# A change to a kernel

A Trainium2 kernel in raw Bass. Each change is traced through the code before it is run; then its result is given, and at the end why.

## The inputs

From the reference program:

~~~python
kernel_name = 'mk_xattn_ffn_d1_seqx_r4_0d354f'
~~~

The reference program's inputs, by name, type and shape:

~~~text
x: float32 [4, 512, 256]
ctx_1024: float32 [4, 512, 256]
mask_Bx1x1xS2_ff0: float32 [4, 1, 1, 512]
L0_xattn_W_Q: float32 [16, 256, 64]
L0_xattn_W_K: float32 [16, 256, 64]
L0_xattn_W_V: float32 [16, 256, 64]
L0_xattn_W_O: float32 [16, 64, 256]
L0_xattn_b_Q: float32 [16, 64]
L0_xattn_b_K: float32 [16, 64]
L0_xattn_b_V: float32 [16, 64]
L0_xattn_b_O: float32 [256]
L0_ffn_shared_w1: float32 [512, 256]
L0_ffn_shared_w2: float32 [256, 512]
L0_ffn_expert_w1: float32 [8, 512, 256]
L0_ffn_expert_w2: float32 [8, 256, 512]
L0_ffn_router_w: float32 [8, 256]
L0_ffn_ln_gamma: float32 [256]
L0_ffn_ln_beta: float32 [256]
~~~

## The kernel

This version passes the check below. Parts that the changes do not touch are left out, as marked.

~~~python
from contextlib import ExitStack
import concourse.bass as bass
from concourse import mybir
F32 = mybir.dt.float32
F32R = mybir.dt.float32r
U32 = mybir.dt.uint32
I32 = mybir.dt.int32
ALU = mybir.AluOpType
ACT = mybir.ActivationFunctionType
AX = mybir.AxisListType
P = 128
B, S, D = 4, 512, 256
T = B * S
NT = T // P
KT = D // P
H, DH = 16, 64
HP = H // 2
QT = S // P
F = 512
FT = F // P
NE = 8
EPS = 1e-5
# ... lines 23 to 28 left out
S_ALL = P * QT * (QT + 1) // 2
T_UNITS = [[0], [1, 3], [2]]
T_W = [S - P * j for j in range(QT)]
T_OFF = {0: 0, 1: T_W[0], 3: T_W[0] + T_W[1], 2: T_W[0] + T_W[1] + T_W[3]}
def wait_alone(eng, s, value, passed):
    eng.wait_ge(s, value)
    eng.sem_inc(passed, 1)
def attention(nc, ap, zt):
    with ExitStack() as ctx:
        def sb(name, shape, dt=F32):
            return ctx.enter_context(nc.sbuf_tensor(name, shape, dt))
# ... lines 40 to 44 left out
def attention_seen_keys(nc, x, ctx_t, mask, wkqv, bkq_d, ident_d, zt, xh, xl, lowest, future):
    ctx = ExitStack()
    with ctx:
        def sb(name, shape, dt=F32):
            return ctx.enter_context(nc.sbuf_tensor(name, shape, dt))
        def sem(name):
            return ctx.enter_context(nc.semaphore(name))
# ... lines 52 to 54 left out
        ident = sb("ident", [P, P])
# ... lines 56 to 60 left out
        stats = sb("stats", [P, 2, QT, 6])
        mv = sb("mv", [P, 2, QT, 2])
        var_eps = sb("var_eps", [P, 2, QT])
        neg_half = sb("neg_half", [P, QT])
        rstd = sb("rstd", [P, 2, QT])
# ... lines 66 to 72 left out
        NSB = 4
        sc = sb("sc", [P, NSB, S_ALL])
        mx = sb("mx", [P, NSB, QT])
# ... lines 76 to 83 left out
        pps = ctx.enter_context(nc.psum_tensor("pps", [P, 2, 512], F32))
        SB_ = [(0, 0), (0, P), (1, 0), (2, 0)]
# ... lines 86 to 89 left out
        s_zero, s_gp, s_tab, passed = sem("s_zero"), sem("s_gp"), sem("s_tab"), sem("passed")
# ... lines 91 to 98 left out
        C = {s_wkq: 16, s_wv: 16, s_skq: 3, s_sv: 2, s_proj: 3 * B, s_hi: 4 * B, s_lo: 4 * B,
# ... lines 100 to 102 left out
        def at(turn, s, k):
            return turn * C[s] + (C[s] + k)
# ... lines 105 to 108 left out
        def split(index, last=False):
# ... lines 110 to 112 left out
        def projected(index, last=False):
# ... lines 114 to 124 left out
        def schedule(eng, step):
            for k in range(-5, 0):
                step(0, k, False)
            with eng.Fori(0, HP - 1) as hp:
                for k in range(NH):
                    step(hp, k, False)
            for k in range(NH):
                step(HP - 1, k, True)
# ... lines 133 to 152 left out
            def turn(hp, last):
                if not last:
                    sp.wait_ge(s_skq, at(hp, s_skq, C[s_skq]))
                    sp.dma_start(wraw[:, 0:2], wkqv[hp + 1, :, 0:2]).then_inc(s_wkq, 16)
                    sp.wait_ge(s_sv, at(hp, s_sv, C[s_sv]))
                    sp.dma_start(wraw[:, 2], wkqv[hp + 1, :, 2]).then_inc(s_wv, 16)
                for u in range(B):
                    sp.wait_ge(s_za, at(hp, s_za, 2 * u + 2))
                    sp.dma_start(zt[hp, :, u * S:(u + 1) * S], zz[:, u % 2]).then_inc(s_zo[u % 2], 16)
# ... lines 162 to 167 left out
        def _(pool):
# ... lines 169 to 179 left out
            def power(b):
                pool.wait_ge(s_ve, b + 1)
                pool.tensor_tensor(rstd[:, b % 2], var_eps[:, b % 2], neg_half[:], ALU.pow).then_inc(s_rstd, 1)
# ... lines 183 to 216 left out
            def step(turn, k, last_turn):
                if head(k + 2, last_turn):
                    n = k + 2
                    wait_alone(pool, s_rc, at(turn, s_rc, n + 1), passed)
                    for i in range(QT):
                        e = sc[:, n % NSB, S_OFF[i]:S_OFF[i] + S_W[i]]
                        pool.tensor_tensor(e, e, rc[:, n % NSB, i:i + 1].to_broadcast([P, S_W[i]]), ALU.mult).then_inc(s_nrm, 1)
                if not last_turn:
                    if k == 1:
                        split_kq(turn, 1)
                    if k == 4:
                        split_v(turn, 1)
            schedule(pool, step)
        @block.tensor
        def _(pe):
# ... lines 232 to 243 left out
            def project(turn, which, u, last_turn, between=None):
# ... lines 245 to 270 left out
            def scores(turn, n):
# ... lines 272 to 274 left out
                for i in range(QT):
                    bank, col = SB_[i]
# ... lines 277 to 286 left out
            def turn_probs(turn, n, units):
                if 0 in units:
                    pe.wait_ge(s_nrm, at(turn, s_nrm, 4 * n + 4))
                for m in units:
                    tiles = T_UNITS[m]
# ... lines 292 to 311 left out
            def step(turn, k, last_turn):
# ... lines 313 to 330 left out
        def _(act):
# ... lines 332 to 347 left out
            def high(turn, which, u, last_turn):
                n = unit(which, u)
                act.wait_ge(s_proj, at(turn, s_proj, projected(n, last_turn)))
                src = pps[:, n % 2, :]
# ... lines 352 to 354 left out
                elif which == Q_:
                    for s in range(2):
                        rows = slice(s * DH, (s + 1) * DH)
# ... lines 358 to 376 left out
            def z_copy(turn, n):
                u, s = n // 2, n % 2
                rows = slice(s * DH, (s + 1) * DH)
# ... lines 380 to 383 left out
            def step(turn, k, last_turn):
                if k >= 0:
                    probs_high(turn, k)
                if head(k + 2, last_turn):
                    exps(turn, k + 2)
                for which, u in step_projections(k, last_turn):
                    high(turn, which, u, last_turn)
                if k >= 0:
                    z_copy(turn, k)
            schedule(act, step)
        @block.vector
        def _(dve):
# ... lines 396 to 435 left out
            def low(turn, which, u, last_turn):
                n = unit(which, u)
                src = pps[:, n % 2, :]
# ... lines 439 to 442 left out
                elif which == Q_:
                    for s in range(2):
                        rows = slice(s * DH, (s + 1) * DH)
# ... lines 446 to 459 left out
            def masked_max(turn, n):
# ... lines 461 to 463 left out
                for i in range(QT):
                    bank, col = SB_[i]
# ... lines 466 to 470 left out
            def negate_max(turn, n):
                dve.wait_ge(s_max, at(turn, s_max, 4 * n + 4))
                dve.tensor_scalar(nm[:, n % NSB, :], mx[:, n % NSB, :], -SCALE, None, ALU.mult).then_inc(s_nm, 1)
                u = (n // 2) % B
                dve.wait_ge(s_low, at(turn, s_low, n))
                dve.tensor_tensor(lowest[:, u], lowest[:, u], mx[:, n % NSB, :], ALU.min).then_inc(s_low, 1)
            def reciprocal(turn, n):
                dve.wait_ge(s_exp, at(turn, s_exp, 4 * n + 4))
                dve.reciprocal(rc[:, n % NSB, :], rs[:, n % NSB, :]).then_inc(s_rc, 1)
            def probs_low(turn, n, m):
# ... lines 481 to 483 left out
                dve.tensor_tensor(pl[:, n % 2, o:o + w], tps[:, g % 2, 0:w], ph[:, n % 2, o:o + w].bitcast(F32),
                                  ALU.subtract).then_inc(s_pl, 1)
            def z_add(turn, n):
                u, s = n // 2, n % 2
                rows = slice(s * DH, (s + 1) * DH)
                dve.wait_ge(s_zc, at(turn, s_zc, n + 1))
                dve.tensor_tensor(zz[rows, u % 2, :], zps[DH:P, :], zz[rows, u % 2, :], ALU.add).then_inc(s_za, 1)
            def step(turn, k, last_turn):
# ... lines 492 to 512 left out
def attention_all_keys(nc, ap, zt, xh, xl, lowest, future):
    ctx = ExitStack()
    with ctx:
        def sb(name, shape, dt=F32):
            return ctx.enter_context(nc.sbuf_tensor(name, shape, dt))
        def sem(name):
            return ctx.enter_context(nc.semaphore(name))
        ident, ones = sb("ident_a", [P, P]), sb("ones_a", [P, P])
# ... lines 521 to 531 left out
        sc = sb("sc_a", [P, S])
        mx, nm, rs, rc = (sb(n, [P, 1]) for n in ("mx_a", "nm_a", "rs_a", "rc_a"))
        pt = sb("pt", [P, QT, P])
        zz = sb("zz_a", [P, S])
        pps = ctx.enter_context(nc.psum_tensor("pps_a", [P, 3, S], F32))
# ... lines 537 to 541 left out
        a_in, a_gp, a_near, a_count, a_again, passed = (sem(n) for n in (
            "a_in", "a_gp", "a_near", "a_count", "a_again", "a_passed"))
        a_ld, a_kqv, a_copy, a_vt, a_sc, a_vec, a_nm, a_exp, a_p, a_pt, a_ptc, a_z, a_out = (sem(n) for n in (
            "a_ld", "a_kqv", "a_copy", "a_vt", "a_sc", "a_vec", "a_nm", "a_exp", "a_p", "a_pt", "a_ptc", "a_z", "a_out"))
        UNITS = [(s, i) for s in range(2) for i in range(QT)]
        C = {a_ld: 48, a_kqv: 1, a_copy: 3, a_vt: 1, a_sc: 8, a_vec: 63, a_nm: 8, a_exp: 8, a_p: 8, a_pt: 8, a_ptc: 8,
             a_z: 8, a_out: 16}
        block = ctx.enter_context(nc.Block())
        def loops(eng, turn):
            eng.wait_ge(a_again, 1)
# ... lines 552 to 557 left out
        def _(sp):
            sp.dma_start(ident[:], ap["ident"]).then_inc(a_in, 16)
            sp.dma_start(bias[:], ap["bkq"]).then_inc(a_in, 16)
            def turn(hp, b, at):
                sp.wait_ge(a_out, at(a_out, 0))
                sp.dma_start(w[:], ap["wkqv"][hp]).then_inc(a_ld, 16)
                sp.dma_start(mask[:], ap["mask"][b]).then_inc(a_ld, 16)
                sp.dma_start(c[:], ap["ctx_t"].rearrange("p k (b n) -> b p k n", b=B)[b]).then_inc(a_ld, 16)
                sp.wait_ge(a_z, at(a_z, 8))
                sp.wait_ge(a_vec, at(a_vec, C[a_vec]))
                sp.dma_start(zt.rearrange("h p (b n) -> h b p n", b=B)[hp, b], zz[:]).then_inc(a_out, 16)
# ... lines 569 to 581 left out
        def _(pe):
# ... lines 583 to 585 left out
            def turn(hp, b, at):
# ... lines 587 to 598 left out
                for g, (s, i) in enumerate(UNITS):
                    rows = slice(s * DH, (s + 1) * DH)
                    pe.wait_ge(a_z, at(a_z, g))
                    pe.matmul(sps[:], kqv[rows, 1, i * P:(i + 1) * P], kqv[rows, 0, :], start=True, stop=True).then_inc(a_sc, 1)
# ... lines 603 to 612 left out
        def _(act):
            def turn(hp, b, at):
                for g in range(len(UNITS)):
                    act.wait_ge(a_nm, at(a_nm, g + 1))
                    act.activation(sc[:], sc[:], ACT.Exp, bias=nm[:], scale=SCALE, accum_out=rs[:]).then_inc(a_exp, 1)
            loops(act, turn)
        @block.vector
        def _(dve):
            dve.memset(ones[:], 1.0).then_inc(a_near, 1)
            dve.scalar_tensor_tensor(out=near[:], in0=lowest[:], scalar=-W8 * FAR_BELOW, in1=future[:],
                                     op0=ALU.add, op1=ALU.is_lt).then_inc(a_near, 1)
            dve.wait_ge(a_near, 2)
            dve.tensor_reduce(nears[:], near[:].rearrange("p b i -> p (b i)"), AX.X, ALU.add).then_inc(a_near, 1)
# ... lines 626 to 631 left out
            def turn(hp, b, at):
                done = [0]
                def link(ins):
                    done[0] += 1
                    ins.then_inc(a_vec, 1)
                    dve.wait_ge(a_vec, at(a_vec, done[0]))
# ... lines 638 to 642 left out
                for which in (0, 1):
                    dve.tensor_scalar(kqv[:, which, :], pps[:, which, :], bias[:, bass.ds(hp, 1), which], None, ALU.add).then_inc(a_copy, 1)
# ... lines 645 to 647 left out
                for g, (s, i) in enumerate(UNITS):
# ... lines 649 to 658 left out
                    dve.tensor_scalar(nm[:], mx[:], -SCALE, None, ALU.mult).then_inc(a_nm, 1)
                    dve.wait_ge(a_exp, at(a_exp, g + 1))
                    link(dve.reciprocal(rc[:], rs[:]))
                    dve.tensor_scalar(sc[:], sc[:], rc[:], None, ALU.mult).then_inc(a_p, 1)
                    dve.wait_ge(a_pt, at(a_pt, g + 1))
                    dve.tensor_copy(pt[:], tps[:]).then_inc(a_ptc, 1)
                    dve.wait_ge(a_z, at(a_z, g + 1))
                    link(dve.tensor_copy(zz[s * DH:(s + 1) * DH, diag], zps[s * DH:(s + 1) * DH, :]))
                assert done[0] == C[a_vec], done
# ... lines 668 to 673 stand in the diff
            return ctx.enter_context(nc.sbuf_tensor(name, shape, dt))
        keep = {
            "x2": sb("x2", [P, NT, D]),
            "h": sb("h", [P, NT, D]),
            "slot": sb("slot", [P, NT], U32),
            "prob": sb("prob", [P, NT]),
            "expert": sb("expert", [P, NA], I32),
            "ident": sb("ident2", [P, P]),
            "t1": sb("t1", [P, NE + 1, KT, F], F32R),
            "t2": sb("t2", [P, NE + 1, FT, D], F32R),
            "s1": sb("s1", [P, NE + 1, F]),
            "s2": sb("s2", [P, NE + 1, D]),
# ... lines 686 to 688 left out
def route(nc, ap, zt, rows_in, x2, h, slot, prob, expert, ident, t1, t2, s1, s2):
    ctx = ExitStack()
    with ctx:
        def sb(name, shape, dt=F32):
            return ctx.enter_context(nc.sbuf_tensor(name, shape, dt))
        def sem(name):
            return ctx.enter_context(nc.semaphore(name))
        wo = sb("wo", [P, HP, D])
        rows = sb("rows", [P, 3, D])
        wr = sb("wr", [P, KT, NE])
        bv = sb("bv", [P, HP])
        bvw = sb("bvw", [P, HP, P])
# ... lines 701 to 709 stand in the diff
        rstd = sb("rstd2", [P, QT])
        neg_half = sb("neg_half2", [P, QT])
        numbers = sb("numbers", [P, NA])
        before = sb("before", [P, P])
# ... lines 714 to 719 left out
        ends = sb("ends", [P, 2, NE])
        first = sb("first", [P, NE])
        pos = sb("pos", [P, NT, NE])
        fslot = sb("fslot", [P, NT])
# ... lines 724 to 775 stand in the diff
                pool.sem_inc(s, c)
            pool.memset(zero[:], 0.0).then_inc(r_gp, 1)
            pool.memset(neg_half[:], -0.5).then_inc(r_gp, 1)
            pool.memset(ones[:], 1.0).then_inc(r_gp, 1)
            pool.iota(numbers[:], pattern=[[1, NA]], base=0, channel_multiplier=0,
                      allow_small_or_imprecise_dtypes=True).then_inc(r_gp, 1)
            pool.wait_ge(r_gp, 4)
            pool.affine_select(out=before[:], in_=ones[:], compare_op=ALU.is_gt, fill=0.0, base=0,
# ... lines 784 to 794 stand in the diff
                pool.tensor_tensor(hb, hb, rows[:, 1:2, :].to_broadcast([P, QT, D]), ALU.mult).then_inc(r_hg, 1)
                pool.wait_ge(r_hx, at(b, r_hx, 0))
# ... lines 797 to 837 stand in the diff
            pe.wait_ge(r_bv, 1)
            for g in range(HP):
                last = pe.matmul(wps[:, 1, 0:D], bvw[:, g, :], wo[:, g, :], start=(g == 0), stop=(g == HP - 1))
            last.then_inc(r_bo, 1)
# ... lines 842 to 850 stand in the diff
                pe.wait_ge(r_add, at(b, r_add, 4 * k + 4))
                pe.matmul(wps[:, 0, :], ones[:], wsum[:, k % 2, 0:F], start=True, stop=True)
                pe.matmul(wps[:, 1, 0:D], ones[:], wsum[:, k % 2, F:], start=True, stop=True).then_inc(r_sum, 1)
            def logits(b):
                pe.wait_ge(r_h, at(b, r_h, 1))
                pe.wait_ge(r_hc, at(b, r_hc, 0))
                for kt in range(KT):
                    for t in range(QT):
                        last = pe.transpose(hps[:, kt, t * P:(t + 1) * P], hx[:, t, kt * P:(kt + 1) * P], ident[:])
                last.then_inc(r_ht, 1)
                pe.wait_ge(r_hc, at(b, r_hc, 1))
                pe.wait_ge(r_e, at(b, r_e, 0))
                for t in range(QT):
# ... lines 864 to 877 stand in the diff
            pe.matmul(cps[:, 0], before[:], hot[:], start=True, stop=True)
# ... lines 879 to 946 stand in the diff
                dve.wait_ge(r_sum, at(b, r_sum, k + 1))
# ... lines 948 to 959 stand in the diff
                    done[0] += 1
                    ins.then_inc(r_link, 1)
                    dve.wait_ge(r_link, at(b, r_link, done[0]))
                def wide(v):
                    return v.rearrange("p (t o) -> p t o", o=1).to_broadcast([P, QT, NE])
                m, e, below, cand = (small[:, n] for n in range(4))
# ... lines 966 to 973 stand in the diff
                link(dve.reciprocal(pr, es))
                link(dve.tensor_tensor(prob[:].rearrange("p (b t) -> p b t", b=B)[:, b], pr, em, ALU.mult))
                link(dve.tensor_tensor(below, e, wide(em), ALU.is_lt))
                link(dve.scalar_tensor_tensor(out=cand, in0=below, scalar=float(NE), in1=iota, op0=ALU.mult, op1=ALU.add))
# ... lines 978 to 990 stand in the diff
            def link(ins):
                done[0] += 1
                ins.then_inc(r_tail, 1)
                dve.wait_ge(r_tail, done[0])
            rank, total = cps[:, 0], cps[:, 1]
            link(dve.tensor_copy(count[:, 0], total))
            src, dst = 0, 1
            for k in (1, 2, 4, 8):
                link(dve.tensor_copy(count[:, dst, 0:k], count[:, src, 0:k]))
                link(dve.tensor_tensor(count[:, dst, k:], count[:, src, k:], count[:, src, 0:NT - k], ALU.add))
                src, dst = dst, src
# ... lines 1002 to 1013 left out
            link(dve.tensor_tensor(first[:], ends[:, a], first[:], ALU.subtract))
            link(dve.tensor_tensor(pos[:], count[:, src], total, ALU.subtract))
            link(dve.tensor_tensor(pos[:], pos[:], rank, ALU.add))
            link(dve.scalar_tensor_tensor(out=pos[:], in0=first[:].rearrange("p (o n) -> p o n", o=1).to_broadcast([P, NT, NE]),
# ... lines 1018 to 1030 stand in the diff
    with ctx:
        def sb(name, shape, dt=F32):
            return ctx.enter_context(nc.sbuf_tensor(name, shape, dt))
        def ps(name):
            return ctx.enter_context(nc.psum_tensor(name, [P, 2, 512], F32))
        def sem(name):
            return ctx.enter_context(nc.semaphore(name))
        hb = sb("hb", [P, 2, D])
        hh, hl = sb("hh", [P, 2, KT, P], F32R), sb("hl", [P, 2, KT, P], F32R)
        zf = sb("zf", [P, 2, F])
# ... lines 1041 to 1059 stand in the diff
            if not isinstance(j, int) or 2 * j + m >= 0:
                eng.wait_ge(s, j * 2 + (m + 1))
        def after_dma(eng, s, n):
            j, m = n
            if not isinstance(j, int) or 2 * j + m >= 0:
                eng.wait_ge(s[m % 2], j * 16 + 16 * (m // 2 + 1))
        def there(n):
            j, m = n
            return not isinstance(j, int) or 0 <= 2 * j + m < NA
        def number(n):
            return n[0] * 2 + n[1]
        def schedule(eng, step):
            def at(m):
                return lambda k: (0, m + k)
            for m in LEAD:
                step(at(m))
            with eng.Fori(0, BODY) as j:
                for m in (LEAD.stop, LEAD.stop + 1):
                    step(lambda k, m=m: (j, m + k))
            for m in (NA - 2, NA - 1, NA):
                step(at(m))
        block = ctx.enter_context(nc.Block())
        @block.sync
        def _(sp):
# ... lines 1084 to 1089 stand in the diff
                step(lambda k, m=m: (0, m + k))
# ... lines 1091 to 1121 stand in the diff
                return pe.value_load(expert[0:1, bass.ds(number(n), 1)], min_val=0, max_val=NE)
            def step(i):
                n = i(2)
                if there(n):
# ... lines 1126 to 1151 left out
                if there(n):
# ... lines 1153 to 1157 left out
                    for v, j in parts:
                        last = pe.matmul(yps[:, k, 0:D], v[:, k, j, :], t2[:, bass.ds(e, 1), j, :].rearrange("p o n -> p (o n)"),
                                         start=((v, j) == parts[0]), stop=((v, j) == parts[-1]))
                    last.then_inc(f_y, 1)
            schedule(pe, step)
# ... lines 1163 to 1168 stand in the diff
                    after(act, f_ht, n)
                    after(act, f_f, i(0))
                    act.activation(hh[:, k].rearrange("p t n -> p (t n)"), hps[:, k, 0:D], ACT.Copy).then_inc(f_hh, 1)
                n = i(0)
# ... lines 1173 to 1176 left out
                    act.activation(gh[:, k].rearrange("p t n -> p (t n)"), gps[:, k, :], ACT.Copy).then_inc(f_gh, 1)
                n = i(1)
                if there(n):
                    k = n[1] % 2
# ... lines 1181 to 1187 stand in the diff
                return dve.value_load(expert[0:1, bass.ds(number(n), 1)], min_val=0, max_val=NE)
            def step(i):
                n = i(2)
                if there(n):
                    k = n[1] % 2
                    after(dve, f_hh, n)
                    dve.tensor_tensor(hl[:, k].rearrange("p t n -> p (t n)"), hps[:, k, 0:D],
                                      hh[:, k].bitcast(F32).rearrange("p t n -> p (t n)"), ALU.subtract).then_inc(f_hl, 1)
                n = i(1)
                if there(n):
# ... lines 1198 to 1201 left out
                    dve.tensor_tensor(zf[:, k], fps[:, k, :], s1[:, bass.ds(e, 1), :].rearrange("p o n -> p (o n)"), ALU.mult).then_inc(f_z, 1)
                n = i(0)
                if there(n):
                    k = n[1] % 2
                    after(dve, f_gh, n)
                    dve.tensor_tensor(gl[:, k].rearrange("p t n -> p (t n)"), gps[:, k, :],
                                      gh[:, k].bitcast(F32).rearrange("p t n -> p (t n)"), ALU.subtract).then_inc(f_gl, 1)
                n = i(-1)
                if there(n):
                    k = n[1] % 2
                    e = block_expert(n)
                    after(dve, f_y, n)
# ... lines 1214 to 1225 stand in the diff
    import concourse.bacc as _bacc
    from concourse import mybir as _mybir
    from concourse.bass_utils import run_bass_kernel_spmd as _run
    a = {k: _np.asarray(v) for k, v in inputs.items()}
# ... lines 1230 to 1254 left out
    rows_in, rows_out = (nc.dram_tensor(n, (NA * P, D), _mybir.dt.float32, kind="Internal").ap() for n in ("rows_in", "rows_out"))
# ... lines 1256 to 1258 left out
~~~

## The check

Each version is built for the chip and then run in the instruction-level simulator with its race detector on. The run must end, and the outputs must be finite and agree with the reference within bounds. A version can fail by a data race, a semaphore race, a deadlock, NaN or inf, wrong values, a read of memory that it has not written, or a refusal by the build. The simulator fills memory that was never written with NaN and refuses most reads of bytes that still belong to an earlier tile.

## Change 1, to the kernel above

~~~diff
--- before.py
+++ after.py
@@ -668,6 +668,7 @@
             loops(dve, turn)
 NB = NT + NE - 1
 NA = NT + NB
+NS = NT // 2
 def feed_forward(nc, ap, zt, rows_in, rows_out, out):
     with ExitStack() as ctx:
         def sb(name, shape, dt=F32):
@@ -701,9 +702,10 @@
         zs = sb("zs", [P, 2, HP, P])
         hx = sb("hx", [P, QT, D])
         hs = sb("hs", [P, KT, S])
-        ww = sb("ww", [P, 2, KT * F + FT * D])
-        wa = sb("wa", [P, 2, KT * F + FT * D])
+        ww = sb("ww", [P, 3, KT * F + FT * D])
+        wa = sb("wa", [P, KT * F + FT * D])
         wsum = sb("wsum", [P, 2, F + D])
+        over = sb("over", [P, F + D])
         stats = sb("stats2", [P, QT, 6])
         mv = sb("mv2", [P, QT, 2])
         ve = sb("ve2", [P, QT])
@@ -724,52 +726,65 @@
         ended = sb("ended", [P, NB, NE])
         fexp = sb("fexp", [P, NB])
         zero = sb("zero", [P, D])
-        ops = ctx.enter_context(nc.psum_tensor("ops", [P, 2, 512], F32))
+        NO = 3
+        ops = ctx.enter_context(nc.psum_tensor("ops", [P, NO, 512], F32))
         hps = ctx.enter_context(nc.psum_tensor("hps", [P, 2, 512], F32))
         wps = ctx.enter_context(nc.psum_tensor("wps", [P, 2, 512], F32))
-        rps = ctx.enter_context(nc.psum_tensor("rps", [P, QT, NE], F32))
-        cps = ctx.enter_context(nc.psum_tensor("cps", [P, 2, NT, NE], F32))
+        last_ps = ctx.enter_context(nc.psum_tensor("last_ps", [P, 512], F32))
+        rps = last_ps[:, 0:QT * NE].rearrange("p (t e) -> p t e", t=QT)
+        cps = last_ps[:, 256:512].rearrange("p (a t e) -> p a t e", a=2, t=NT)
         r_in, r_gp, r_x, r_bv, r_bo, r_xb, passed, r_fill = (sem(n) for n in (
             "r_in", "r_gp", "r_x", "r_bv", "r_bo", "r_xb", "r_passed", "r_fill"))
         r_z = [sem("r_z0"), sem("r_z1")]
-        r_w = [sem(f"r_w{k}") for k in range(2)]
-        r_abs, r_sgn, r_add, r_sum, r_size, r_big, r_t = (sem(n) for n in (
-            "r_abs", "r_sgn", "r_add", "r_sum", "r_size", "r_big", "r_t"))
+        r_w = [sem(f"r_w{k}") for k in range(3)]
+        r_abs, r_add, r_sum, r_size, r_over, r_div, r_round, r_t = (sem(n) for n in (
+            "r_abs", "r_add", "r_sum", "r_size", "r_over", "r_div", "r_round", "r_t"))
         r_o, r_res, r_dve, r_link, r_ve, r_pow, r_n2, r_hg, r_h, r_ht, r_hc, r_log, r_e, r_ez = (sem(n) for n in (
             "r_o", "r_res", "r_dve", "r_link", "r_ve", "r_pow", "r_n2", "r_hg", "r_h", "r_ht", "r_hc", "r_log", "r_e", "r_ez"))
-        r_hot, r_cnt, r_tail, r_rows, r_sct, r_hx = sem("r_hot"), sem("r_cnt"), sem("r_tail"), sem("r_rows"), sem("r_sct"), sem("r_hx")
-        NNORM, NSOFT = 5 * QT, 8
-        C = {r_z[0]: 32, r_z[1]: 32, r_o: QT, r_res: QT, r_dve: NNORM, r_link: NSOFT, r_ve: 2, r_pow: 2, r_n2: 1, r_hg: 1,
+        r_hot, r_cnt, r_tail, r_rows, r_hx = sem("r_hot"), sem("r_cnt"), sem("r_tail"), sem("r_rows"), sem("r_hx")
+        NNORM, NSOFT = 2 * QT, 8
+        C = {r_z[0]: 32, r_z[1]: 32, r_o: QT, r_xb: 1, r_res: QT, r_dve: NNORM, r_link: NSOFT, r_ve: 1, r_pow: 1, r_n2: 1, r_hg: 1,
              r_h: 1, r_ht: 1, r_hc: 1, r_hx: 1, r_log: 1, r_e: 1, r_ez: 1,
-             r_w[0]: 32, r_w[1]: 16, r_abs: 3, r_sgn: 3, r_add: 12, r_sum: 3, r_size: 6, r_big: 6, r_t: 6}
+             r_w[0]: 16, r_w[1]: 16, r_w[2]: 16, r_abs: 3, r_add: 12, r_sum: 3, r_size: 6, r_over: 6, r_div: 6, r_round: 3, r_t: 3}
         WK = 3
         TURNS = (NE + 1) // WK
         assert TURNS * WK == NE + 1 and TURNS == B - 1
         W1 = KT * F
         def at(turn, s, k):
             return turn * C[s] + (C[s] + k)
-        def wait_reuse(eng, turn, k):
-            eng.wait_ge(r_t, at(turn, r_t, (0, -2, 2)[k]))
+        def bank(t):
+            return t % NO
+        def turns(eng, turn):
+            with eng.Fori(0, TURNS - 1) as b:
+                turn(b, True)
+            turn(TURNS - 1, False)
         block = ctx.enter_context(nc.Block())
         @block.sync
         def _(sp):
-            for d, s in ((ident, "ident"), (wo, "wo"), (rows, "rows"), (wr, "wr"), (bv, "bv")):
+            for d, s in ((wo, "wo"), (bv, "bv"), (rows, "rows"), (ident, "ident"), (wr, "wr")):
                 sp.dma_start(d[:], ap[s]).then_inc(r_in, 16)
             sp.dma_start(x2[:], ap["x"].rearrange("(t p) d -> p t d", p=P)).then_inc(r_x, 16)
-            def heads_out(b):
+            def heads_out(b, tiles=range(QT)):
                 zv = zt.rearrange("h p (b t q) -> b t p h q", b=B, q=P)
-                for t in range(QT):
+                for t in tiles:
                     sp.wait_ge(r_o, at(b, r_o, t - 1))
                     sp.dma_start(zs[:, t % 2], zv[b, t]).then_inc(r_z[t % 2], 16)
-            heads_out(0)
+            def weights(b):
+                for k in range(WK):
+                    sp.wait_ge(r_t, at(b, r_t, k - 2))
+                    sp.dma_start(ww[:, k], ap["w"][b * WK + k]).then_inc(r_w[k], 16)
+            def turn(b, more):
+                heads_out(b + 1)
+                if more:
+                    weights(b + 1)
+            heads_out(0, (0, 1))
+            weights(0)
+            heads_out(0, (2, 3))
             sp.wait_ge(r_gp, 1)
-            sp.dma_start(rows_in[T:].rearrange("(n p) d -> p n d", p=P),
+            sp.dma_start(rows_in[NS * P:(NS + NB) * P].rearrange("(n p) d -> p n d", p=P),
                          zero[:].rearrange("p (o d) -> p o d", o=1).to_broadcast([P, NB, D])).then_inc(r_fill, 16)
-            with sp.Fori(0, B - 1) as b:
-                for k in range(WK):
-                    wait_reuse(sp, b, k)
-                    sp.dma_start(ww[:, k % 2], ap["w"][b * WK + k]).then_inc(r_w[k % 2], 16)
-                heads_out(b + 1)
+            turns(sp, turn)
+            sp.wait_ge(r_fill, 16)
         @block.gpsimd
         def _(pool):
             for s, c in C.items():
@@ -784,11 +799,12 @@
                                pattern=[[1, P]], channel_multiplier=-1).then_inc(r_gp, 1)
             pool.wait_ge(r_x, 16)
             pool.wait_ge(r_bv, 2)
-            pool.tensor_tensor(x2[:], x2[:], rows[:, 0:1, :].to_broadcast([P, NT, D]), ALU.add).then_inc(r_xb, 1)
-            def powers(b):
-                for k in range(2):
-                    pool.wait_ge(r_ve, at(b, r_ve, k + 1))
-                    pool.tensor_tensor(rstd[:], ve[:], neg_half[:], ALU.pow).then_inc(r_pow, 1)
+            def add_bias(b):
+                xb = x2[:].rearrange("p (b t) d -> p b t d", b=B)[:, b]
+                pool.tensor_tensor(xb, xb, rows[:, 0:1, :].to_broadcast([P, QT, D]), ALU.add).then_inc(r_xb, 1)
+            def power(b):
+                pool.wait_ge(r_ve, at(b, r_ve, 1))
+                pool.tensor_tensor(rstd[:], ve[:], neg_half[:], ALU.pow).then_inc(r_pow, 1)
             def scale_shift(b):
                 hb = h[:].rearrange("p (b t) d -> p b t d", b=B)[:, b]
                 wait_alone(pool, r_n2, at(b, r_n2, 1), passed)
@@ -797,41 +813,28 @@
                 wait_alone(pool, r_hg, at(b, r_hg, 1), passed)
                 pool.tensor_tensor(hx[:], hb, rows[:, 2:3, :].to_broadcast([P, QT, D]), ALU.add).then_inc(r_h, 1)
             def size_sums(b, k):
-                a1 = wa[:, k % 2, 0:W1].rearrange("p (t n) -> p t n", t=KT)
-                a2 = wa[:, k % 2, W1:].rearrange("p (t n) -> p t n", t=FT)
-                pool.wait_ge(r_sum, at(b, r_sum, k - 1 if k != 1 else -1))
+                a1 = wa[:, 0:W1].rearrange("p (t n) -> p t n", t=KT)
+                a2 = wa[:, W1:].rearrange("p (t n) -> p t n", t=FT)
+                pool.wait_ge(r_sum, at(b, r_sum, (0, -1, 1)[k]))
                 wait_alone(pool, r_abs, at(b, r_abs, k + 1), passed)
                 pool.tensor_tensor(wsum[:, k % 2, 0:F], a1[:, 0], a1[:, 1], ALU.add).then_inc(r_add, 1)
                 pool.tensor_tensor(wsum[:, k % 2, F:], a2[:, 0], a2[:, 1], ALU.add).then_inc(r_add, 1)
                 for j in range(2, FT):
                     wait_alone(pool, r_add, at(b, r_add, 4 * k + j), passed)
                     pool.tensor_tensor(wsum[:, k % 2, F:], wsum[:, k % 2, F:], a2[:, j], ALU.add).then_inc(r_add, 1)
-            def ternary(b, k):
-                pool.wait_ge(r_sgn, at(b, r_sgn, k + 1))
-                wait_alone(pool, r_big, at(b, r_big, 2 * k + 2), passed)
-                e = b * WK + k
-                pool.tensor_tensor(t1[:, bass.ds(e, 1)].rearrange("p o t n -> p (o t n)"), wa[:, k % 2, 0:W1], ww[:, k % 2, 0:W1],
-                                   ALU.mult).then_inc(r_t, 1)
-                pool.tensor_tensor(t2[:, bass.ds(e, 1)].rearrange("p o t n -> p (o t n)"), wa[:, k % 2, W1:], ww[:, k % 2, W1:],
-                                   ALU.mult).then_inc(r_t, 1)
-            powers(0)
+            def turn(b, more):
+                add_bias(b + 1)
+                if more:
+                    for k in range(WK):
+                        size_sums(b + 1, k)
+                power(b + 1)
+                scale_shift(b + 1)
+            add_bias(0)
+            for k in range(WK):
+                size_sums(0, k)
+            power(0)
             scale_shift(0)
-            with pool.Fori(0, B - 1) as b:
-                size_sums(b, 0)
-                size_sums(b, 1)
-                ternary(b, 0)
-                size_sums(b, 2)
-                ternary(b, 1)
-                powers(b + 1)
-                ternary(b, 2)
-                scale_shift(b + 1)
-            pool.wait_ge(r_fill, 16)
-            pool.wait_ge(r_rows, 16 * B)
-            pool.wait_ge(r_hx, at(B - 1, r_hx, 1))
-            pool.wait_ge(r_tail, TAIL)
-            for t in range(NT):
-                pool.indirect_dma_start(rows_in, bass.IndirectOffsetOnAxis(ap=slot[:, t:t + 1], axis=0), h[:, t, :], None).then_inc(r_sct, 16)
-            pool.wait_ge(r_sct, 16 * NT)
+            turns(pool, turn)
         @block.tensor
         def _(pe):
             pe.wait_ge(r_in, 80)
@@ -842,9 +845,9 @@
             def project(b):
                 for t in range(QT):
                     pe.wait_ge(r_z[t % 2], at(b, r_z[t % 2], 16 * (t // 2 + 1)))
-                    pe.wait_ge(r_res, at(b, r_res, t - 1))
+                    pe.wait_ge(r_res, at(b, r_res, max(t - NO + 1, 0)))
                     for g in range(HP):
-                        last = pe.matmul(ops[:, t % 2, 0:D], zs[:, t % 2, g, :], wo[:, g, :], start=(g == 0), stop=(g == HP - 1))
+                        last = pe.matmul(ops[:, bank(t), 0:D], zs[:, t % 2, g, :], wo[:, g, :], start=(g == 0), stop=(g == HP - 1))
                     last.then_inc(r_o, 1)
             def sizes(b, k):
                 pe.wait_ge(r_size, at(b, r_size, 2 * k))
@@ -864,14 +867,17 @@
                     for kt in range(KT):
                         last = pe.matmul(rps[:, t, :], hs[:, kt, t * P:(t + 1) * P], wr[:, kt, :], start=(kt == 0), stop=(kt == 1))
                 last.then_inc(r_log, 1)
+            def turn(b, more):
+                project(b + 1)
+                logits(b)
+                if more:
+                    for k in range(WK):
+                        sizes(b + 1, k)
             pe.wait_ge(r_gp, 3)
             project(0)
-            with pe.Fori(0, B - 1) as b:
-                sizes(b, 0)
-                sizes(b, 1)
-                project(b + 1)
-                sizes(b, 2)
-                logits(b)
+            for k in range(WK):
+                sizes(0, k)
+            turns(pe, turn)
             logits(B - 1)
             pe.wait_ge(r_hot, B)
             pe.wait_ge(r_gp, 5)
@@ -879,68 +885,56 @@
             pe.matmul(cps[:, 1], ones[:], hot[:], start=True, stop=True).then_inc(r_cnt, 1)
         @block.scalar
         def _(act):
-            def weights(b, k):
-                act.wait_ge(r_w[k % 2], at(b, r_w[k % 2], 16 * (k // 2 + 1)))
-                act.activation(wa[:, k % 2], ww[:, k % 2], ACT.Abs).then_inc(r_abs, 1)
-                act.wait_ge(r_abs, at(b, r_abs, k + 1))
-                act.activation(ww[:, k % 2], ww[:, k % 2], ACT.Sign).then_inc(r_sgn, 1)
-            def router(b):
+            def sizes(b, k):
+                act.wait_ge(r_w[k], at(b, r_w[k], 16))
+                act.wait_ge(r_add, at(b, r_add, 4 * k))
+                act.activation(wa[:], ww[:, k], ACT.Abs).then_inc(r_abs, 1)
+            def router(b, loop_half=False):
                 act.wait_ge(r_ht, at(b, r_ht, 1))
                 act.wait_ge(r_log, at(b, r_log, 0))
                 act.activation(hs[:], hps[:], ACT.Copy).then_inc(r_hc, 1)
                 act.activation(h[:].rearrange("p (b t) d -> p b t d", b=B)[:, b], hx[:], ACT.Copy).then_inc(r_hx, 1)
                 wait_alone(act, r_hx, at(b, r_hx, 1), passed)
-                act.dma_start(rows_in[0:T].rearrange("(b t p) d -> b p t d", b=B, p=P)[b],
+                at_row = b * S if loop_half else (NB * P + b * S)
+                act.dma_start(rows_in[bass.ds(at_row, S)].rearrange("(t p) d -> p t d", p=P),
                               h[:].rearrange("p (b t) d -> p b t d", b=B)[:, b]).then_inc(r_rows, 16)
                 act.wait_ge(r_e, at(b, r_e, 1))
                 act.activation(small[:, 1], small[:, 0], ACT.Exp).then_inc(r_ez, 1)
-            with act.Fori(0, B - 1) as b:
-                for k in range(WK):
-                    weights(b, k)
-                router(b)
+            def turn(b, more):
+                if more:
+                    for k in range(WK):
+                        sizes(b + 1, k)
+                router(b, more)
+            for k in range(WK):
+                sizes(0, k)
+            turns(act, turn)
             router(B - 1)
+            act.wait_ge(r_rows, 16 * B)
         @block.vector
         def _(dve):
             dve.wait_ge(r_in, 80)
             dve.tensor_copy(bvw[:], bv[:].rearrange("p (h o) -> p h o", o=1).to_broadcast([P, HP, P])).then_inc(r_bv, 1)
             dve.wait_ge(r_bo, 1)
             dve.tensor_tensor(rows[:, 0, :], rows[:, 0, :], wps[:, 1, 0:D], ALU.add).then_inc(r_bv, 1)
-            dve.wait_ge(r_xb, 1)
+            def tile(v, b, t):
+                return v[:, bass.ds(b * QT + t, 1), :].rearrange("p o d -> p (o d)")
+            def residual(b, t):
+                dve.wait_ge(r_xb, at(b, r_xb, 1))
+                dve.wait_ge(r_o, at(b, r_o, t + 1))
+                dve.tensor_tensor(tile(x2, b, t), ops[:, bank(t), 0:D], tile(x2, b, t), ALU.add).then_inc(r_res, 1)
             def norms(b):
-                done = [0]
-                def link(ins):
-                    done[0] += 1
-                    ins.then_inc(r_dve, 1)
-                    dve.wait_ge(r_dve, at(b, r_dve, done[0]))
-                def tile(v, t):
-                    return v[:, bass.ds(b * QT + t, 1), :].rearrange("p o d -> p (o d)")
-                def norm(src, k):
-                    for t in range(QT):
-                        dve.bn_stats(stats[:, t, :], tile(src, t)).then_inc(r_dve, 1)
-                    done[0] += QT
-                    wait_alone(dve, r_dve, at(b, r_dve, done[0]), passed)
-                    for t in range(QT):
-                        dve.bn_aggr(mv[:, t, :], stats[:, t, :]).then_inc(r_dve, 1)
-                    done[0] += QT
-                    wait_alone(dve, r_dve, at(b, r_dve, done[0]), passed)
-                    dve.tensor_scalar(ve[:], mv[:, :, 1], EPS, None, ALU.add).then_inc(r_ve, 1)
-                    dve.wait_ge(r_pow, at(b, r_pow, k + 1))
-                    for t in range(QT):
-                        last = dve.tensor_scalar(tile(h, t), tile(src, t), mv[:, t, 0:1], rstd[:, t:t + 1], ALU.subtract, ALU.mult)
-                        if k == 0:
-                            last.then_inc(r_dve, 1)
-                    if k == 0:
-                        done[0] += QT
-                        wait_alone(dve, r_dve, at(b, r_dve, done[0]), passed)
-                    else:
-                        last.then_inc(r_n2, 1)
+                wait_alone(dve, r_res, at(b, r_res, QT), passed)
                 for t in range(QT):
-                    dve.wait_ge(r_o, at(b, r_o, t + 1))
-                    dve.tensor_tensor(tile(x2, t), ops[:, t % 2, 0:D], tile(x2, t), ALU.add).then_inc(r_res, 1)
-                wait_alone(dve, r_res, at(b, r_res, QT), passed)
-                norm(x2, 0)
-                norm(h, 1)
-                assert done[0] == C[r_dve], done
+                    dve.bn_stats(stats[:, t, :], tile(x2, b, t)).then_inc(r_dve, 1)
+                wait_alone(dve, r_dve, at(b, r_dve, QT), passed)
+                for t in range(QT):
+                    dve.bn_aggr(mv[:, t, :], stats[:, t, :]).then_inc(r_dve, 1)
+                dve.wait_ge(r_dve, at(b, r_dve, 2 * QT))
+                dve.tensor_scalar(ve[:], mv[:, :, 1], 1.0 + EPS, EPS * EPS, ALU.mult, ALU.add).then_inc(r_ve, 1)
+                dve.wait_ge(r_pow, at(b, r_pow, 1))
+                for t in range(QT):
+                    last = dve.tensor_scalar(tile(h, b, t), tile(x2, b, t), mv[:, t, 0:1], rstd[:, t:t + 1], ALU.subtract, ALU.mult)
+                last.then_inc(r_n2, 1)
             def weights(b, k):
                 e = bass.ds(b * WK + k, 1)
                 sc1, sc2 = s1[:, e, :].rearrange("p o n -> p (o n)"), s2[:, e, :].rearrange("p o n -> p (o n)")
@@ -948,12 +942,17 @@
                 dve.tensor_scalar(sc1, wps[:, 0, :], 1.0 / D, 1e-5, ALU.mult, ALU.max).then_inc(r_size, 1)
                 dve.tensor_scalar(sc2, wps[:, 1, 0:D], 1.0 / F, 1e-5, ALU.mult, ALU.max).then_inc(r_size, 1)
                 dve.wait_ge(r_size, at(b, r_size, 2 * k + 2))
-                a1 = wa[:, k % 2, 0:W1].rearrange("p (t n) -> p t n", t=KT)
-                a2 = wa[:, k % 2, W1:].rearrange("p (t n) -> p t n", t=FT)
-                dve.scalar_tensor_tensor(out=a1, in0=a1, scalar=2.0, in1=s1[:, e, :].to_broadcast([P, KT, F]),
-                                         op0=ALU.mult, op1=ALU.is_gt).then_inc(r_big, 1)
-                dve.scalar_tensor_tensor(out=a2, in0=a2, scalar=2.0, in1=s2[:, e, :].to_broadcast([P, FT, D]),
-                                         op0=ALU.mult, op1=ALU.is_gt).then_inc(r_big, 1)
+                dve.reciprocal(over[:, 0:F], sc1).then_inc(r_over, 1)
+                dve.reciprocal(over[:, F:], sc2).then_inc(r_over, 1)
+                dve.wait_ge(r_over, at(b, r_over, 2 * k + 2))
+                for first, size, tiles, sc in ((0, W1, KT, over[:, 0:F]), (W1, FT * D, FT, over[:, F:])):
+                    wv = ww[:, k, first:first + size].rearrange("p (t n) -> p t n", t=tiles)
+                    dve.tensor_tensor(wv, wv, sc.rearrange("p (o n) -> p o n", o=1).to_broadcast([P, tiles, size // tiles]), ALU.mult).then_inc(r_div, 1)
+                dve.wait_ge(r_div, at(b, r_div, 2 * k + 2))
+                dve.tensor_scalar(ww[:, k], ww[:, k], ROUND, ROUND, ALU.add, ALU.subtract).then_inc(r_round, 1)
+                dve.wait_ge(r_round, at(b, r_round, k + 1))
+                dve.tensor_scalar(t1[:, e].rearrange("p o t n -> p (o t n)"), ww[:, k, 0:W1], 1.0, -1.0, ALU.min, ALU.max)
+                dve.tensor_scalar(t2[:, e].rearrange("p o t n -> p (o t n)"), ww[:, k, W1:], 1.0, -1.0, ALU.min, ALU.max).then_inc(r_t, 1)
             def softmax(b):
                 done = [0]
                 def link(ins):
@@ -966,8 +965,8 @@
                 mx, em, es, ix, pr = (tiny[:, n] for n in range(5))
                 iota = numbers[:, 0:NE].rearrange("p (o n) -> p o n", o=1).to_broadcast([P, QT, NE])
                 dve.wait_ge(r_log, at(b, r_log, 1))
-                link(dve.tensor_reduce(mx, rps[:], AX.X, ALU.max))
-                dve.tensor_tensor(m, rps[:], wide(mx), ALU.subtract).then_inc(r_e, 1)
+                link(dve.tensor_reduce(mx, rps, AX.X, ALU.max))
+                dve.tensor_tensor(m, rps, wide(mx), ALU.subtract).then_inc(r_e, 1)
                 dve.wait_ge(r_ez, at(b, r_ez, 1))
                 link(dve.tensor_reduce(em, e, AX.X, ALU.max))
                 link(dve.tensor_reduce(es, e, AX.X, ALU.add))
@@ -978,13 +977,20 @@
                 link(dve.tensor_reduce(ix, cand, AX.X, ALU.min))
                 dve.tensor_tensor(hot[:].rearrange("p (b t) e -> p b t e", b=B)[:, b], iota, wide(ix), ALU.is_equal).then_inc(r_hot, 1)
                 assert done[0] == C[r_link], done
+            def turn(b, more):
+                weights(b, 0)
+                residual(b + 1, 0)
+                weights(b, 1)
+                residual(b + 1, 1)
+                residual(b + 1, 2)
+                weights(b, 2)
+                residual(b + 1, 3)
+                norms(b + 1)
+                softmax(b)
+            for t in range(QT):
+                residual(0, t)
             norms(0)
-            with dve.Fori(0, B - 1) as b:
-                weights(b, 0)
-                weights(b, 1)
-                norms(b + 1)
-                weights(b, 2)
-                softmax(b)
+            turns(dve, turn)
             softmax(B - 1)
             dve.wait_ge(r_cnt, 1)
             done = [0]
@@ -1018,13 +1024,14 @@
                                           scalar=float(P), in1=pos[:], op0=ALU.mult, op1=ALU.add))
             link(dve.tensor_tensor(pos[:], pos[:], hot[:], ALU.mult))
             link(dve.tensor_reduce(fslot[:], pos[:], AX.X, ALU.add))
-            link(dve.tensor_scalar(slot[:], fslot[:], float(T), None, ALU.add))
+            link(dve.tensor_scalar(slot[:], fslot[:], float(NS * P), None, ALU.add))
             link(dve.tensor_tensor(ended[:], numbers[:, 0:NB].rearrange("p (n o) -> p n o", o=1).to_broadcast([P, NB, NE]),
                                    end.to_broadcast([P, NB, NE]), ALU.is_ge))
             link(dve.tensor_reduce(fexp[:], ended[:], AX.X, ALU.add))
-            link(dve.tensor_scalar(expert[:, NT:NA], fexp[:], 1.0, float(NE), ALU.add, ALU.min))
-            link(dve.tensor_scalar(expert[:, 0:NT], numbers[:, 0:NT], 0.0, None, ALU.mult))
+            link(dve.tensor_scalar(expert[:], numbers[:], 0.0, None, ALU.mult))
+            link(dve.tensor_scalar(expert[:, NS:NS + NB], fexp[:], 1.0, float(NE), ALU.add, ALU.min))
             assert done[0] == TAIL, done[0]
+ROUND = 1.5 * 2.0 ** 23
 TAIL = 29
 def run_experts(nc, rows_in, rows_out, out, x2, h, slot, prob, expert, ident, t1, t2, s1, s2):
     ctx = ExitStack()
@@ -1041,19 +1048,18 @@
         gf = sb("gf", [P, 2, F])
         gh, gl = sb("gh", [P, 2, FT, P], F32R), sb("gl", [P, 2, FT, P], F32R)
         yb = sb("yb", [P, 2, D])
-        GB = 4
-        ysh = sb("ysh", [P, GB, D])
-        yrt = sb("yrt", [P, GB, D])
+        ysh = sb("ysh", [P, NT, D])
+        yrt = sb("yrt", [P, NT, D])
         hps, fps, gps, yps = ps("hps3"), ps("fps"), ps("gps"), ps("yps")
         f_ld = [sem("f_ld0"), sem("f_ld1")]
         f_st = [sem("f_st0"), sem("f_st1")]
         f_ht, f_hh, f_hl, f_f, f_z, f_silu, f_gt, f_gh, f_gl, f_y, f_yb, passed = (sem(n) for n in (
             "f_ht", "f_hh", "f_hl", "f_f", "f_z", "f_silu", "f_gt", "f_gh", "f_gl", "f_y", "f_yb", "f_passed"))
-        f_sh = [sem(f"f_sh{k}") for k in range(GB)]
-        f_rt = [sem(f"f_rt{k}") for k in range(GB)]
+        f_sh = [sem(f"f_sh{k}") for k in range(3)]
+        f_rt, f_sct = sem("f_rt"), sem("f_sct")
         f_mid, f_sum, f_out = sem("f_mid"), sem("f_sum"), sem("f_out")
-        LEAD = range(-4, 3)
-        BODY = (NA - 5) // 2
+        LEAD = range(-4, NS - 3)
+        BODY = (NA - 2 - LEAD.stop) // 2
         assert LEAD.stop + 2 * BODY == NA - 2
         def after(eng, s, n):
             j, m = n
@@ -1084,6 +1090,8 @@
             def step(i):
                 n = i(4)
                 if there(n):
+                    if isinstance(n[0], int) and n[1] == NS:
+                        sp.wait_ge(f_sct, 16 * NT)
                     after(sp, f_ht, i(2))
                     sp.dma_start(hb[:, n[1] % 2], rows_in.rearrange("(n p) d -> n p d", p=P)[number(n)]).then_inc(f_ld[n[1] % 2], 16)
             for m in LEAD:
@@ -1091,31 +1099,28 @@
             with sp.Fori(0, BODY - 1) as j:
                 for m in (LEAD.stop, LEAD.stop + 1):
                     step(lambda k, m=m: (j, m + k))
-            sh = rows_out.rearrange("(t p) d -> t p d", p=P)
-            for s in range(2):
-                sp.wait_ge(f_st[s], 16 * ((NA + 1 - s) // 2))
-            for t in range(NT):
-                if t >= GB:
-                    sp.wait_ge(f_mid, t - GB + 1)
-                sp.dma_start(ysh[:, t % GB], sh[t]).then_inc(f_sh[t % GB], 16)
+            sh = rows_out.rearrange("(t p) d -> p t d", p=P)
+            for n in (NS - 2, NS - 1):
+                sp.wait_ge(f_st[n % 2], 16 * (n // 2 + 1))
+            sp.dma_start(ysh[:, 0:NS], sh[:, 0:NS]).then_inc(f_sh[0], 16)
+            for t in range(NS, NT):
+                n = NB + t
+                sp.wait_ge(f_st[n % 2], 16 * (n // 2 + 1))
+                sp.dma_start(ysh[:, t], sh[:, n]).then_inc(f_sh[1 + t % 2], 16)
             for t in range(NT):
                 sp.wait_ge(f_sum, t + 1)
                 sp.dma_start(out.rearrange("(t p) d -> t p d", p=P)[t], x2[:, t, :]).then_inc(f_out, 16)
             sp.wait_ge(f_out, 16 * NT)
         @block.gpsimd
         def _(pool):
-            def step(i):
-                n = i(-1)
-                if there(n):
-                    after(pool, f_yb, n)
-                    pool.dma_start(rows_out.rearrange("(n p) d -> n p d", p=P)[number(n)], yb[:, n[1] % 2]).then_inc(f_st[n[1] % 2], 16)
-            schedule(pool, step)
-            for s in range(2):
-                pool.wait_ge(f_st[s], 16 * ((NA + 1 - s) // 2))
             for t in range(NT):
-                if t >= GB:
-                    pool.wait_ge(f_sum, t - GB + 1)
-                pool.indirect_dma_start(yrt[:, t % GB, :], None, rows_out, bass.IndirectOffsetOnAxis(ap=slot[:, t:t + 1], axis=0)).then_inc(f_rt[t % GB], 16)
+                pool.indirect_dma_start(rows_in, bass.IndirectOffsetOnAxis(ap=slot[:, t:t + 1], axis=0), h[:, t, :], None).then_inc(f_sct, 16)
+            for n in (NS + NB - 2, NS + NB - 1):
+                pool.wait_ge(f_st[n % 2], 16 * (n // 2 + 1))
+            for t in range(NT):
+                pool.indirect_dma_start(yrt[:, t, :], None, rows_out, bass.IndirectOffsetOnAxis(ap=slot[:, t:t + 1], axis=0)).then_inc(f_rt, 16)
+            pool.wait_ge(f_sh[0], 16)
+            pool.tensor_tensor(x2[:, 0:NS], x2[:, 0:NS], ysh[:, 0:NS], ALU.add).then_inc(f_mid, 1)
         @block.tensor
         def _(pe):
             def block_expert(n):
@@ -1163,6 +1168,9 @@
         @block.scalar
         def _(act):
             def step(i):
+                n = i(-2)
+                if there(n):
+                    store(n)
                 n = i(2)
                 if there(n):
                     k = n[1] % 2
@@ -1181,7 +1189,11 @@
                     after(act, f_z, n)
                     after(act, f_gt, i(-1))
                     act.activation(gf[:, k], zf[:, k], ACT.Silu).then_inc(f_silu, 1)
+            def store(n):
+                after(act, f_yb, n)
+                act.dma_start(rows_out.rearrange("(n p) d -> n p d", p=P)[number(n)], yb[:, n[1] % 2]).then_inc(f_st[n[1] % 2], 16)
             schedule(act, step)
+            store((0, NA - 1))
         @block.vector
         def _(dve):
             def block_expert(n):
@@ -1214,12 +1226,15 @@
                     after_dma(dve, f_st, i(-3))
                     dve.tensor_tensor(yb[:, k], yps[:, k, 0:D], s2[:, bass.ds(e, 1), :].rearrange("p o n -> p (o n)"), ALU.mult).then_inc(f_yb, 1)
             schedule(dve, step)
+            dve.wait_ge(f_rt, 16 * NT)
             for t in range(NT):
-                dve.wait_ge(f_sh[t % GB], 16 * (t // GB + 1))
-                dve.tensor_tensor(x2[:, t, :], x2[:, t, :], ysh[:, t % GB], ALU.add).then_inc(f_mid, 1)
-                dve.wait_ge(f_mid, t + 1)
-                dve.wait_ge(f_rt[t % GB], 16 * (t // GB + 1))
-                dve.scalar_tensor_tensor(out=x2[:, t, :], in0=yrt[:, t % GB], scalar=prob[:, t:t + 1], in1=x2[:, t, :],
+                if t < NS:
+                    dve.wait_ge(f_mid, 1)
+                else:
+                    dve.wait_ge(f_sh[1 + t % 2], 16 * ((t - NS) // 2 + 1))
+                    dve.tensor_tensor(x2[:, t, :], x2[:, t, :], ysh[:, t], ALU.add).then_inc(f_mid, 1)
+                    dve.wait_ge(f_mid, t - NS + 2)
+                dve.scalar_tensor_tensor(out=x2[:, t, :], in0=yrt[:, t], scalar=prob[:, t:t + 1], in1=x2[:, t, :],
                                          op0=ALU.mult, op1=ALU.add).then_inc(f_sum, 1)
 def kernel(**inputs):
     import numpy as _np
~~~

### Trace

1. The hunks in order, with NT=16, NB=23, NA=39, NS=8, WK=3, TURNS=3.
   - `NS` is added.
   - `ww` goes from 2 to 3 slots and `wa` from 2 to 1; `over` [P,768] is new.
   - `ops` gets 3 banks; `rps` and `cps` become views of one bank, `last_ps`.
   - Semaphores: `r_w` becomes three; `r_sgn`, `r_big`, `r_sct` go; `r_over`, `r_div`, `r_round` come; `r_xb` joins `C`; counts in `C` change.
   - SP order and the `rows_in` layout change.
   - Pool: bias per quarter, one power per turn, `ternary` and the scatter leave.
   - PE: `turn` is project(b+1), logits(b), sizes(b+1,0..2).
   - ACT: `sizes` with Abs only; `router` takes its row from `at_row`.
   - DVE: `residual` is split out, one norm replaces two, and `weights` divides, rounds and clamps.
   - `slot` and `expert` are renumbered.
   - Experts: the scatter is on Pool, stores are on ACT, `ysh` and `yrt` have 16 tiles, and the final sums are split.

2. PSUM. `ops` 3 + `hps` 2 + `wps` 2 + `last_ps` 1 = 8 banks, all that exist. `rps` takes columns 0 to 31 and `cps` 256 to 511. The `cps` matmuls have `start=True` in the bank of `rps`, so could they meet a live read? PE waits `r_hot` for B, and DVE increments it after its last read of `rps`. The skill page "PSUM" says that `first_mm` clears bits and not data, so nothing pending is lost.

3. The `ops` ring. `bank(t)` gives 0,1,2,0. For t=3 PE waits `at(b, r_res, 1)`, which is residual t=0 of that turn. For t=0 of the next turn the wait is `at(b, r_res, 0)`, all four earlier residuals. Reuse is ordered.

4. The `ww` ring. SP waits `at(b, r_t, k-2)`, without the base 3b+k-2. The last use of slot k is weights(b-1,k), which makes the count 3(b-1)+k+1, the same number. For b=0, k=2 the value is 3, met by Pool's initial `sem_inc`. For `wa`, ACT waits `r_add` at 4k, so all adds of the previous unit are done. Closed.

5. Counts per turn in `C`: `r_dve` 4+4=8; `r_ve`, `r_pow`, `r_xb` 1; `r_size`, `r_over`, `r_div` 6; `r_round`, `r_t` 3; `r_add` 12. All match.

6. Arithmetic. Two norms in a row give (x-m)/sqrt(v(1+EPS)+EPS²); the new `ve` is that expression. `ROUND` is 1.5·2^23, so adding and subtracting it rounds to an integer in fp32, and the clamp gives -1, 0 or 1. A reciprocal product can differ from the old comparison only very near one half. `ROUND` is a module name set before the call.

7. Does the startup make progress? PE issues `project(0)`, then sizes(0,0), sizes(0,1), sizes(0,2), and only then `turns`, whose first act is `project(1)`. Pool runs add_bias(0) and three `size_sums`. For k=2 it needs `at(0, r_sum, 1)`, that is sizes(0,0) only, which PE reaches after `project(0)`. Pool then runs power(0) and scale_shift(0). DVE finishes residual(0,0..3) and norms(0). No block up to here.

8. DVE enters turn 0: `weights(b, 0)`, `residual(b + 1, 0)`, `weights(b, 1)`. weights(0,0) waits for `r_sum` of unit 0, which has come, and raises `r_size` from its base 6 to 8. PE's sizes(0,1) waits `at(0, r_size, 2)` = 8 and proceeds.

9. PE is now at sizes(0,2), whose first line is `pe.wait_ge(r_size, at(b, r_size, 2 * k))`, so it needs 6+4=10. The only printed increments past the base are the two `tensor_scalar` instructions in DVE's `weights`. The value is 8 until weights(0,1) runs.

10. DVE, before weights(0,1), is in residual(1,0). It waits `at(1, r_xb, 1)` = 3, which Pool reaches with add_bias(1). Then comes `dve.wait_ge(r_o, at(b, r_o, t + 1))` with b=1, t=0: 4+4+1=9. `project(0)` gave 4 on top of the base 4, so `r_o` is 8. The ninth comes from `project(1)`, t=0, which stands behind sizes(0,2) in PE's stream.

11. Can anything break the circle? Both waits are plain program-order waits, and no other engine increments `r_size` or `r_o` after the initial `sem_inc`. The old order was sizes 0, sizes 1, `project(b+1)`, sizes 2 on PE against weights 0, weights 1, norms on DVE. There weights(b,1) came before any wait on `project(b+1)`. The new DVE order inserts a wait for it while PE has moved it behind sizes(b,2). The cycle is PE on `r_size` ≥ 10 and DVE on `r_o` ≥ 9, on every schedule.

12. SBUF space, since the total is near the limit. Kept tensors: `x2` and `h` 32768, `t1` and `t2` 73728, `s1` and `s2` 27648, the small ones 796, together 134940. Printed route tensors: `wo` 8192, `rows` 3072, `wr` and `bv` 96, `bvw` 4096, `zs` 8192, `hx` and `hs` 8192, `ww` and `wa` 32768, `wsum` 6144, `over` 3072, the rest 3368, together 77192. The sum is 212132 against about 208 KiB (212992), by the skill page "SBUF". Six lines are left out here. `ones`, `small`, `tiny`, `hot` and `count` are used but their shapes are unseen; by their use they would add about 2640 bytes. That would pass 212992 by 1780, but the page's figure is approximate and the builder's setting is in left-out lines. This is a real risk of a refusal, not settled by printed lines.

13. The `rows_in` layout. ACT writes rows b·512 for b=0,1, then 23·128+1024 = block 31 for b=2 and block 35 for b=3. Zero fill covers blocks 8 to 30, and `slot` starts at NS·P. The regions are disjoint and agree with `expert[:, NS:NS+NB]`. SP waits `r_fill` and ACT waits `r_rows` for 64 before the route part ends.

14. Expert loop. LEAD is range(-4,5), BODY is (39-2-5)//2=16, and 5+32=37=NA-2, so the assertion holds. In `step` SP waits `f_sct` at n=8; with i(4) that is m=4, the last LEAD step, so the static test is reached. ACT stores n=i(-2), and the last call `store((0, NA-1))` covers block 38. The m=NA step covers 37. For `ysh`, t=8..15 read blocks 31..38 after their `f_st`. These close.

15. Weighing. The cycle in steps 9 and 10 is complete in printed lines and certain once the kernel runs. The space excess of step 12 would come earlier if real, but rests on unseen shapes and an approximate limit. The forecast is that PE stands at sizes(0,2) and DVE at residual(1,0), and the run does not end.

Verdict before the run: it deadlocks (chance of passing: 3 in 100).

### Result

The version was refused by the build.

~~~text
AssertionError: ran out of SBUF while allocating tensor ends (dt.float32[128, 2, 8]); need 64B, have 0B (base=229344, top=229344)
  line 1271, in kernel: feed_forward(nc, ap, zt, rows_in, rows_out, out)
  line 688, in feed_forward: route(nc, ap, zt, rows_in, **keep)
  line 722, in route: ends = sb("ends", [P, 2, NE])
  line 694, in sb: return ctx.enter_context(nc.sbuf_tensor(name, shape, dt))
~~~

## Trying a fix

Step 12 raised this fault: `ends` needs 64 B and has 0 B at 229344, with 2464 B more printed behind it. `over`, 3072 B, is the addition; `bvw` is idle after `r_bo`. Steps 9 and 10's circle stands too, and `f_sh` loads two tiles apart share a semaphore unordered.

~~~diff
--- before.py
+++ after.py
@@ -706,5 +706,5 @@
         wa = sb("wa", [P, KT * F + FT * D])
         wsum = sb("wsum", [P, 2, F + D])
-        over = sb("over", [P, F + D])
+        over = bvw[:, 0:(F + D) // P, :].rearrange("p h n -> p (h n)")
         stats = sb("stats2", [P, QT, 6])
         mv = sb("mv2", [P, QT, 2])
@@ -980,6 +980,6 @@
             def turn(b, more):
                 weights(b, 0)
+                weights(b, 1)
                 residual(b + 1, 0)
-                weights(b, 1)
                 residual(b + 1, 1)
                 residual(b + 1, 2)
@@ -1107,4 +1107,6 @@
                 n = NB + t
                 sp.wait_ge(f_st[n % 2], 16 * (n // 2 + 1))
+                if t >= NS + 2:
+                    sp.wait_ge(f_sh[1 + t % 2], 16 * ((t - NS) // 2))
                 sp.dma_start(ysh[:, t], sh[:, n]).then_inc(f_sh[1 + t % 2], 16)
             for t in range(NT):
~~~

Removing 3072 B covers the 2528 B from `ends` on, leaving 544. DVE writes the shared bytes only after `r_bo`, when PE has read `bvw`. `weights(b, 1)` now frees sizes(b,2) before DVE needs `project(b + 1)`, and `weights(b, 2)` waits on nothing behind it. SP's added wait orders each `f_sh` pair. The remaining risk is the flattened view being rejected or a race elsewhere in the large change; passing is more likely than not. Chance of passing: 77 in 100.

The patched version passed the check.

The run confirms that the build now fits and the check ends (not run on a chip). The patch cures the space fault and keeps the change. The forecast's 2528 and 544 and the cause's 2464 include padding: the shapes give 2524, 548 and 2460. The `weights` reorder gives up `residual(b + 1, 0)` between the first two; PE could instead run `project` tile 0 of b+1 before sizes(b,2). That hunk and the `f_sh` wait were not tested alone.

## Why change 1 failed

Every tensor opened in one context holds its bytes until that context closes, so all the tensors open at once, those on left-out lines included, must fit together. Trading a `wa` slot for a `ww` slot is neutral, 8192 B per partition each way; only `over` grows the layout. Before the change, `route` ended about 544 B below the limit, and that spare space protected it.

On a chip. The build refuses this version, so no program exists and nothing reaches a chip.

The trace in hindsight. Step 12 had the fault and did not follow it through. Its printed sum of 212132 B recounts correctly and leaves about 700 B under the limit of about 212,800. The shapes it called unseen are largely fixed by use: `ones` is a [P, P] matmul operand, 512 B, and `count[:, 0]` receives `total`, so with its two slots `count` takes 1024 B. These two alone pass the limit. Calling the limit approximate was no answer: the message's top less the 16 KiB scratch is 212960, only 32 B from step 12's figure.

Step 15 then ranked a runtime cycle above a build refusal, though a build refusal is met first. The cycle of steps 9 to 11 follows from the printed waits (not run). The patched version lacks it, since DVE there runs `weights(b, 1)` before it waits for `project(b + 1)`.

Step 14 closed too soon. Tiles 8, 10, 12 and 14 share `f_sh[1]` with several DMAs possibly in flight, so partial increments of a later one can meet the wait for 16, as the Trainium skill's DMA page warns (not run). The patched version makes SP wait for the earlier load first.

To carry over. When a change adds an SBUF tensor to a nearly full kernel, add up the bytes, taking shapes not printed from their uses, and settle that total before weighing any runtime fault, because the build refuses first.
